# Raw Bass DLRM tower: gathers, split-bf16 pair selection, products, gram matrices and MLP, with hand-counted semaphores over five engine streams

A Trainium2 kernel in raw Bass, reviewed for correctness before it was run.

## The reference

~~~python
import numpy as np
import jax
import jax.numpy as jnp
def _softmax(x, axis=-1):
    return jax.nn.softmax(x, axis=axis)
def _gelu(x):
    return jax.nn.gelu(x, approximate=True)
def _silu(x):
    return jax.nn.silu(x)
def _sigmoid(x):
    return jax.nn.sigmoid(x)
def _layernorm(x, axis=-1, eps=1e-05):
    m = jnp.mean(x, axis=axis, keepdims=True)
    v = jnp.var(x, axis=axis, keepdims=True)
    return (x - m) / jnp.sqrt(v + eps)
def _scatter_add(tgt, idx, src, axis=0):
    return tgt.at[idx].add(src)
def _segment_sum(src, seg, n):
    return jax.ops.segment_sum(src, seg, n)
kernel_name = 'mk_dlrm_tower_d1_rec_r8_d4c152'
def setup_inputs(seed: int=0):
    np.random.seed(seed)
    _w = jnp.asarray
    def _rec_inputs():
        import jax
        import jax.numpy as jnp
        _tk = jax.random.key(seed)
        dense_ctx = jax.random.normal(jax.random.fold_in(_tk, 190), (2048, 16), jnp.float32)
        ids = jnp.stack([jax.random.randint(jax.random.fold_in(_tk, 200 + f), (2048,), 0, v, jnp.int32) for f, v in enumerate([1000, 12500, 1250, 1250, 1000, 12500, 1250, 125000, 1000, 1000, 125000, 12500, 125000, 1250, 125000, 1250, 1000, 125000, 1000, 12500, 1000, 1250, 12500, 1250, 1250, 1250, 125000, 1250, 1250, 125000, 1000, 1000, 1250, 12500, 1250, 1000, 1000, 1000, 1000])], axis=1)
        tbl_0 = 0.05 * jax.random.normal(jax.random.fold_in(_tk, 500 + 0), (1000, 32), jnp.float32)
        tbl_1 = 0.05 * jax.random.normal(jax.random.fold_in(_tk, 500 + 1), (12500, 32), jnp.float32)
        tbl_2 = 0.05 * jax.random.normal(jax.random.fold_in(_tk, 500 + 2), (1250, 32), jnp.float32)
        tbl_3 = 0.05 * jax.random.normal(jax.random.fold_in(_tk, 500 + 3), (1250, 32), jnp.float32)
        tbl_4 = 0.05 * jax.random.normal(jax.random.fold_in(_tk, 500 + 4), (1000, 32), jnp.float32)
        tbl_5 = 0.05 * jax.random.normal(jax.random.fold_in(_tk, 500 + 5), (12500, 32), jnp.float32)
        tbl_6 = 0.05 * jax.random.normal(jax.random.fold_in(_tk, 500 + 6), (1250, 32), jnp.float32)
        tbl_7 = 0.05 * jax.random.normal(jax.random.fold_in(_tk, 500 + 7), (125000, 32), jnp.float32)
        tbl_8 = 0.05 * jax.random.normal(jax.random.fold_in(_tk, 500 + 8), (1000, 32), jnp.float32)
        tbl_9 = 0.05 * jax.random.normal(jax.random.fold_in(_tk, 500 + 9), (1000, 32), jnp.float32)
        tbl_10 = 0.05 * jax.random.normal(jax.random.fold_in(_tk, 500 + 10), (125000, 32), jnp.float32)
        tbl_11 = 0.05 * jax.random.normal(jax.random.fold_in(_tk, 500 + 11), (12500, 32), jnp.float32)
        tbl_12 = 0.05 * jax.random.normal(jax.random.fold_in(_tk, 500 + 12), (125000, 32), jnp.float32)
        tbl_13 = 0.05 * jax.random.normal(jax.random.fold_in(_tk, 500 + 13), (1250, 32), jnp.float32)
        tbl_14 = 0.05 * jax.random.normal(jax.random.fold_in(_tk, 500 + 14), (125000, 32), jnp.float32)
        tbl_15 = 0.05 * jax.random.normal(jax.random.fold_in(_tk, 500 + 15), (1250, 32), jnp.float32)
        tbl_16 = 0.05 * jax.random.normal(jax.random.fold_in(_tk, 500 + 16), (1000, 32), jnp.float32)
        tbl_17 = 0.05 * jax.random.normal(jax.random.fold_in(_tk, 500 + 17), (125000, 32), jnp.float32)
        tbl_18 = 0.05 * jax.random.normal(jax.random.fold_in(_tk, 500 + 18), (1000, 32), jnp.float32)
        tbl_19 = 0.05 * jax.random.normal(jax.random.fold_in(_tk, 500 + 19), (12500, 32), jnp.float32)
        tbl_20 = 0.05 * jax.random.normal(jax.random.fold_in(_tk, 500 + 20), (1000, 32), jnp.float32)
        tbl_21 = 0.05 * jax.random.normal(jax.random.fold_in(_tk, 500 + 21), (1250, 32), jnp.float32)
        tbl_22 = 0.05 * jax.random.normal(jax.random.fold_in(_tk, 500 + 22), (12500, 32), jnp.float32)
        tbl_23 = 0.05 * jax.random.normal(jax.random.fold_in(_tk, 500 + 23), (1250, 32), jnp.float32)
        tbl_24 = 0.05 * jax.random.normal(jax.random.fold_in(_tk, 500 + 24), (1250, 32), jnp.float32)
        tbl_25 = 0.05 * jax.random.normal(jax.random.fold_in(_tk, 500 + 25), (1250, 32), jnp.float32)
        tbl_26 = 0.05 * jax.random.normal(jax.random.fold_in(_tk, 500 + 26), (125000, 32), jnp.float32)
        tbl_27 = 0.05 * jax.random.normal(jax.random.fold_in(_tk, 500 + 27), (1250, 32), jnp.float32)
        tbl_28 = 0.05 * jax.random.normal(jax.random.fold_in(_tk, 500 + 28), (1250, 32), jnp.float32)
        tbl_29 = 0.05 * jax.random.normal(jax.random.fold_in(_tk, 500 + 29), (125000, 32), jnp.float32)
        tbl_30 = 0.05 * jax.random.normal(jax.random.fold_in(_tk, 500 + 30), (1000, 32), jnp.float32)
        tbl_31 = 0.05 * jax.random.normal(jax.random.fold_in(_tk, 500 + 31), (1000, 32), jnp.float32)
        tbl_32 = 0.05 * jax.random.normal(jax.random.fold_in(_tk, 500 + 32), (1250, 32), jnp.float32)
        tbl_33 = 0.05 * jax.random.normal(jax.random.fold_in(_tk, 500 + 33), (12500, 32), jnp.float32)
        tbl_34 = 0.05 * jax.random.normal(jax.random.fold_in(_tk, 500 + 34), (1250, 32), jnp.float32)
        tbl_35 = 0.05 * jax.random.normal(jax.random.fold_in(_tk, 500 + 35), (1000, 32), jnp.float32)
        tbl_36 = 0.05 * jax.random.normal(jax.random.fold_in(_tk, 500 + 36), (1000, 32), jnp.float32)
        tbl_37 = 0.05 * jax.random.normal(jax.random.fold_in(_tk, 500 + 37), (1000, 32), jnp.float32)
        tbl_38 = 0.05 * jax.random.normal(jax.random.fold_in(_tk, 500 + 38), (1000, 32), jnp.float32)
        _rk = jax.random.fold_in(_tk, 7)
        W_top1 = 0.0693375 * jax.random.normal(jax.random.fold_in(_tk, 801), (208, 512), jnp.float32)
        W_top2 = 0.0441942 * jax.random.normal(jax.random.fold_in(_tk, 802), (512, 256), jnp.float32)
        W_top3 = 0.0625 * jax.random.normal(jax.random.fold_in(_tk, 803), (256, 1), jnp.float32)
        b_top1 = jnp.zeros((512,), jnp.float32)
        b_top2 = jnp.zeros((256,), jnp.float32)
        return (dense_ctx, ids, tbl_0, tbl_1, tbl_2, tbl_3, tbl_4, tbl_5, tbl_6, tbl_7, tbl_8, tbl_9, tbl_10, tbl_11, tbl_12, tbl_13, tbl_14, tbl_15, tbl_16, tbl_17, tbl_18, tbl_19, tbl_20, tbl_21, tbl_22, tbl_23, tbl_24, tbl_25, tbl_26, tbl_27, tbl_28, tbl_29, tbl_30, tbl_31, tbl_32, tbl_33, tbl_34, tbl_35, tbl_36, tbl_37, tbl_38, W_top1, b_top1, W_top2, b_top2, W_top3)
    dense_ctx, ids, tbl_0, tbl_1, tbl_2, tbl_3, tbl_4, tbl_5, tbl_6, tbl_7, tbl_8, tbl_9, tbl_10, tbl_11, tbl_12, tbl_13, tbl_14, tbl_15, tbl_16, tbl_17, tbl_18, tbl_19, tbl_20, tbl_21, tbl_22, tbl_23, tbl_24, tbl_25, tbl_26, tbl_27, tbl_28, tbl_29, tbl_30, tbl_31, tbl_32, tbl_33, tbl_34, tbl_35, tbl_36, tbl_37, tbl_38, W_top1, b_top1, W_top2, b_top2, W_top3 = _rec_inputs()
    def _L0_rec_setup():
        import jax, jax.numpy as jnp
        import numpy as np
        LAYER_SIZES = (128, 128)
        def _cin_layer(h0, h, W):
            F0, Fi = (h0.shape[1], h.shape[1])
            K = W.shape[1]
            Wr = W.reshape(F0, Fi, K)
            return jnp.einsum('bid,bjd,ijk->bkd', h0, h, Wr)
        key = jax.random.key(seed)
        k1, k2, k3 = jax.random.split(key, 3)
        B, F0, D = (256, 39, 32)
        F1 = LAYER_SIZES[0] // 2
        x = jax.random.normal(k1, (B, F0, D), dtype=jnp.float32)
        W1 = jax.random.normal(k2, (F0 * F0, LAYER_SIZES[0]), dtype=jnp.float32) * 0.05
        W2 = jax.random.normal(k3, (F0 * F1, LAYER_SIZES[1]), dtype=jnp.float32) * 0.05
        return {'x': x, 'W1': W1, 'W2': W2}
    _L0_rec_all = _L0_rec_setup()
    _L0_rec_in = {k: v for k, v in _L0_rec_all.items() if k in ('W1', 'W2')}
    del _L0_rec_all
    return {'dense_ctx': dense_ctx, 'ids': ids, 'tbl_0': tbl_0, 'tbl_1': tbl_1, 'tbl_2': tbl_2, 'tbl_3': tbl_3, 'tbl_4': tbl_4, 'tbl_5': tbl_5, 'tbl_6': tbl_6, 'tbl_7': tbl_7, 'tbl_8': tbl_8, 'tbl_9': tbl_9, 'tbl_10': tbl_10, 'tbl_11': tbl_11, 'tbl_12': tbl_12, 'tbl_13': tbl_13, 'tbl_14': tbl_14, 'tbl_15': tbl_15, 'tbl_16': tbl_16, 'tbl_17': tbl_17, 'tbl_18': tbl_18, 'tbl_19': tbl_19, 'tbl_20': tbl_20, 'tbl_21': tbl_21, 'tbl_22': tbl_22, 'tbl_23': tbl_23, 'tbl_24': tbl_24, 'tbl_25': tbl_25, 'tbl_26': tbl_26, 'tbl_27': tbl_27, 'tbl_28': tbl_28, 'tbl_29': tbl_29, 'tbl_30': tbl_30, 'tbl_31': tbl_31, 'tbl_32': tbl_32, 'tbl_33': tbl_33, 'tbl_34': tbl_34, 'tbl_35': tbl_35, 'tbl_36': tbl_36, 'tbl_37': tbl_37, 'tbl_38': tbl_38, 'W_top1': W_top1, 'b_top1': b_top1, 'W_top2': W_top2, 'b_top2': b_top2, 'W_top3': W_top3, 'L0_rec_W1': _L0_rec_in['W1'], 'L0_rec_W2': _L0_rec_in['W2']}
def reference(dense_ctx, ids, tbl_0, tbl_1, tbl_2, tbl_3, tbl_4, tbl_5, tbl_6, tbl_7, tbl_8, tbl_9, tbl_10, tbl_11, tbl_12, tbl_13, tbl_14, tbl_15, tbl_16, tbl_17, tbl_18, tbl_19, tbl_20, tbl_21, tbl_22, tbl_23, tbl_24, tbl_25, tbl_26, tbl_27, tbl_28, tbl_29, tbl_30, tbl_31, tbl_32, tbl_33, tbl_34, tbl_35, tbl_36, tbl_37, tbl_38, W_top1, b_top1, W_top2, b_top2, W_top3, L0_rec_W1, L0_rec_W2):
    import jax
    import jax.numpy as jnp
    def _L0_rec_ref(x, W1, W2):
        import jax, jax.numpy as jnp
        import numpy as np
        LAYER_SIZES = (128, 128)
        def _cin_layer(h0, h, W):
            F0, Fi = (h0.shape[1], h.shape[1])
            K = W.shape[1]
            Wr = W.reshape(F0, Fi, K)
            return jnp.einsum('bid,bjd,ijk->bkd', h0, h, Wr)
        conv1 = _cin_layer(x, x, W1)
        half = LAYER_SIZES[0] // 2
        hidden1 = conv1[:, :half, :]
        final1 = conv1[:, half:, :]
        conv2 = _cin_layer(x, hidden1, W2)
        final = jnp.concatenate([final1, conv2], axis=1)
        return jnp.sum(final, axis=2)
    e = jnp.stack([tbl_0[ids[:, 0]], tbl_1[ids[:, 1]], tbl_2[ids[:, 2]], tbl_3[ids[:, 3]], tbl_4[ids[:, 4]], tbl_5[ids[:, 5]], tbl_6[ids[:, 6]], tbl_7[ids[:, 7]], tbl_8[ids[:, 8]], tbl_9[ids[:, 9]], tbl_10[ids[:, 10]], tbl_11[ids[:, 11]], tbl_12[ids[:, 12]], tbl_13[ids[:, 13]], tbl_14[ids[:, 14]], tbl_15[ids[:, 15]], tbl_16[ids[:, 16]], tbl_17[ids[:, 17]], tbl_18[ids[:, 18]], tbl_19[ids[:, 19]], tbl_20[ids[:, 20]], tbl_21[ids[:, 21]], tbl_22[ids[:, 22]], tbl_23[ids[:, 23]], tbl_24[ids[:, 24]], tbl_25[ids[:, 25]], tbl_26[ids[:, 26]], tbl_27[ids[:, 27]], tbl_28[ids[:, 28]], tbl_29[ids[:, 29]], tbl_30[ids[:, 30]], tbl_31[ids[:, 31]], tbl_32[ids[:, 32]], tbl_33[ids[:, 33]], tbl_34[ids[:, 34]], tbl_35[ids[:, 35]], tbl_36[ids[:, 36]], tbl_37[ids[:, 37]], tbl_38[ids[:, 38]]], axis=1)
    z = _L0_rec_ref(e, L0_rec_W1, L0_rec_W2)
    z = z.reshape(z.shape[0], -1)
    h = jnp.concatenate([z, dense_ctx], axis=1)
    h = jnp.maximum(h @ W_top1 + b_top1, 0.0)
    h = jnp.maximum(h @ W_top2 + b_top2, 0.0)
    y = h @ W_top3
    return y
_drawn_inputs = setup_inputs
def setup_inputs(seed=0):
    import zlib
    import numpy as np
    out = dict(_drawn_inputs(seed))
    spreads = {'b_top1': (0.0, 0.1), 'b_top2': (0.0, 0.1)}
    factors = {'tbl_0': 4.813,
     'tbl_1': 4.709,
     'tbl_2': 4.95,
     'tbl_3': 4.926,
     'tbl_4': 4.826,
     'tbl_5': 4.445,
     'tbl_6': 4.769,
     'tbl_7': 4.637,
     'tbl_8': 4.919,
     'tbl_9': 4.91,
     'tbl_10': 4.9,
     'tbl_11': 4.507,
     'tbl_12': 4.739,
     'tbl_13': 4.59,
     'tbl_14': 4.453,
     'tbl_15': 4.79,
     'tbl_16': 4.532,
     'tbl_17': 4.63,
     'tbl_18': 4.834,
     'tbl_19': 5.021,
     'tbl_20': 5.027,
     'tbl_21': 4.94,
     'tbl_22': 5.033,
     'tbl_23': 4.94,
     'tbl_24': 4.678,
     'tbl_25': 4.731,
     'tbl_26': 4.774,
     'tbl_27': 4.642,
     'tbl_28': 4.66,
     'tbl_29': 4.789,
     'tbl_30': 4.231,
     'tbl_31': 4.747,
     'tbl_32': 5.007,
     'tbl_33': 4.437,
     'tbl_34': 4.958,
     'tbl_35': 4.781,
     'tbl_36': 5.106,
     'tbl_37': 4.747,
     'tbl_38': 4.639,
     'L0_rec_W2': 5.552}
    for name, (base, spread) in spreads.items():
        noise = np.random.default_rng([zlib.crc32(name.encode()), seed]).standard_normal(out[name].shape)
        drawn = base * np.exp(spread * noise) if base else spread * noise
        out[name] = jnp.asarray(drawn.astype(out[name].dtype))
    for name, factor in factors.items():
        out[name] = (out[name] * factor).astype(out[name].dtype)
    return out
~~~

## The kernel

A first version; none has passed the check yet.

The kernel computes the two CIN layers and the top MLP for 2048 samples in eight rounds of two 128-sample tiles. Each gathered tile is turned on VectorE, split into three bf16 parts and turned again on TensorE. 0/1 selection matmuls then rebuild exact fp32 field rows, so that 20 cyclic shifts cover every field pair once. Products feed a fp32 matmul for the hidden half, while the summed outputs come from per-sample gram matrices. Each engine runs its own loop, with PE selecting two uses ahead into two PSUM buffers and every hand-over counted on a semaphore.

~~~python
from contextlib import ExitStack
import concourse.bass as bass
from concourse import mybir
F32 = mybir.dt.float32
BF16 = mybir.dt.bfloat16
I32 = mybir.dt.int32
ALU = mybir.AluOpType
ACT = mybir.ActivationFunctionType
FIELDS = 39
DIM = 32
BATCH = 2048
TILE = 128
GROUPS = 4
BLOCKS = TILE // GROUPS
ROUNDS = BATCH // (2 * TILE)
QUARTERS = 4
QCOLS = TILE * DIM // QUARTERS
QBLOCKS = BLOCKS // QUARTERS
HALF = QCOLS // 2
HID = 64
FIN2 = 128
COPIES = 3
ROWS = COPIES * FIELDS
SHIFTS = (FIELDS + 1) // 2
CHUNKS = -(-SHIFTS // COPIES)
LAST_ROWS = (SHIFTS - COPIES * (CHUNKS - 1)) * FIELDS
HALF_F = (FIELDS + 1) // 2
PADDED = 2 * HALF_F
GCOLS = 2 * GROUPS * HALF_F
GRAM_BATCHES = (3, 3, 2)
RING = 4
TOP1, TOP2, CTX = 512, 256, 16
M1, M2 = TOP1 // 128, TOP2 // 128
PAIR = 2 * TILE
A_AT = 5
USES = CHUNKS + 1
AUX_ROUND = 2 * (QUARTERS + QUARTERS * (1 + len(GRAM_BATCHES))) + 6
AUX_END = 1 + len(GRAM_BATCHES) + 6
Y_COPY = 2 * (1 + len(GRAM_BATCHES)) + 6
Y_LAST = AUX_END - QUARTERS
class Count:
    def __init__(self, start, n=0):
        self.start, self.n = start, n
    def next(self):
        self.n += 1
        return self.n
    def value(self, n=None):
        return self.start + (self.n if n is None else n)
def aux_start(i):
    return i * AUX_ROUND - (AUX_END - QUARTERS)
def product_rows(chunk):
    return LAST_ROWS if chunk == CHUNKS - 1 else ROWS
def uses_of_quarter():
    return [*range(A_AT), "left", *range(A_AT, CHUNKS)]
def dlrm_tower(nc, dense_t, ids, tables, w1_pairs, w1_mirrored, w1_final, w2_pairs,
               w_top1, b_top1, w_top2, b_top2, w_top3, selection, ident_bf, ident_f, y):
    ctx = ExitStack()
    with ctx:
        def sb(name, shape, dt=F32):
            return ctx.enter_context(nc.sbuf_tensor(name, shape, dt))
        def pb(name, shape, dt=F32):
            return ctx.enter_context(nc.psum_tensor(name, shape, dt))
        def sem(name):
            return ctx.enter_context(nc.semaphore(name))
        w_pair = sb("w_pair", [ROWS, CHUNKS, HID])
        w_mirror = sb("w_mirror", [ROWS, CHUNKS, HID])
        w_final = sb("w_final", [128, HALF_F, HID])
        w_second = sb("w_second", [128, HALF_F, FIN2])
        wt1_z1 = sb("wt1_z1", [128, TOP1])
        wt1_z2 = sb("wt1_z2", [128, TOP1])
        wt1_ctx = sb("wt1_ctx", [CTX, TOP1])
        wt2 = sb("wt2", [128, M1, TOP2])
        wt3 = sb("wt3", [128, M2])
        bias1 = sb("bias1", [128, M1])
        bias2 = sb("bias2", [128, M2])
        select = sb("select", [ROWS, 1 + CHUNKS, 128], BF16)
        eye_bf = sb("eye_bf", [128, 128], BF16)
        eye_f = sb("eye_f", [128, 128])
        ids_sb = [sb(f"ids_sb{p}", [TILE, FIELDS], I32) for p in range(2)]
        x_rows = [sb(f"x_rows{p}", [TILE, FIELDS * DIM]) for p in range(2)]
        x_gd = [sb(f"x_gd{p}", [128, PADDED, BLOCKS]) for p in range(2)]
        x_rest = sb("x_rest", [128, BLOCKS, FIELDS])
        x_parts = sb("x_parts", [128, BLOCKS, COPIES, FIELDS], BF16)
        x_cols = [sb(f"x_cols{p}", [ROWS, QUARTERS, QCOLS], BF16) for p in range(2)]
        left = [sb(f"left{q}", [ROWS, QCOLS]) for q in range(2)]
        product = [sb(f"product{r}", [ROWS, QCOLS]) for r in range(RING)]
        hidden = [sb(f"hidden{q}", [128, HALF]) for q in range(2)]
        hx = sb("hx", [128, BLOCKS, 2 * HID])
        x_diag = sb("x_diag", [128, BLOCKS, 2, GROUPS, HALF_F])
        gram_h = sb("gram_h", [128, HALF_F, PAIR])
        gram_x = sb("gram_x", [128, HALF_F, PAIR])
        z1 = sb("z1", [128, PAIR])
        z2 = sb("z2", [128, PAIR])
        ctx_t = sb("ctx_t", [CTX, PAIR])
        top1 = sb("top1", [128, M1, PAIR])
        top2 = sb("top2", [128, M2, PAIR])
        y_sb = sb("y_sb", [1, PAIR])
        selected_ps = [pb(f"selected_ps{s}", [128, QCOLS]) for s in range(2)]
        hidden_ps = [pb(f"hidden_ps{q}", [128, HALF]) for q in range(2)]
        aux_ps = [pb(f"aux_ps{n}", [128, HALF]) for n in range(2)]
        consts = sem("consts_loaded")
        ids_loaded = [sem(f"ids_loaded{p}") for p in range(2)]
        gathered = [sem(f"gathered{p}") for p in range(2)]
        ctx_loaded = sem("ctx_loaded")
        cleared = sem("buffers_cleared")
        weights_ready = sem("pair_weights_summed")
        x_turned = sem("x_turned")
        high_ready = sem("high_part_ready")
        rest_ready = sem("rest_ready")
        mid_ready = sem("mid_part_ready")
        parts_ready = sem("x_parts_ready")
        spread = sem("x_spread")
        selected = sem("selected")
        left_copied = sem("left_copied")
        products = sem("products_ready")
        summed = sem("products_summed")
        hidden_copied = sem("hidden_copied")
        aux_ready = sem("aux_ready")
        aux_copied = sem("aux_copied")
        y_free = sem("y_free")
        y_stored = sem("y_stored")
        CONSTS = [
            (w_pair[:], w1_pairs), (w_mirror[:], w1_mirrored), (select[:], selection),
            (eye_bf[:], ident_bf), (eye_f[:], ident_f), (w_final[:], w1_final), (w_second[:], w2_pairs),
            (wt1_z1[0:HID, :], w_top1[0:HID, :]), (wt1_z1[HID:2 * HID, :], w_top1[0:HID, :]),
            (wt1_z2[:], w_top1[HID:HID + FIN2, :]), (wt1_ctx[:], w_top1[HID + FIN2:, :]),
            (wt2[:], w_top2.rearrange("(m p) n -> p m n", p=128)),
            (wt3[:], w_top3), (bias1[:], b_top1), (bias2[:], b_top2),
        ]
        block = ctx.enter_context(nc.Block())
        @block.sync
        def _(sp):
            def load_ids(i, p):
                sp.dma_start(ids_sb[p][:], ids[bass.ds((2 * i + p) * TILE, TILE), :])\
                  .then_inc(ids_loaded[p], 16)
            def load_ctx(i):
                sp.dma_start(ctx_t[:], dense_t[:, bass.ds(i * PAIR, PAIR)]).then_inc(ctx_loaded, 16)
            def store_y(i):
                last = isinstance(i, int) and i == ROUNDS
                sp.wait_ge(aux_copied, aux_start(i) + (Y_LAST if last else Y_COPY))
                sp.dma_start(y[:, bass.ds((i - 1) * PAIR, PAIR)], y_sb[:]).then_inc(y_stored, 16)
                sp.wait_ge(y_stored, 16 * i)
                sp.sem_inc(y_free, 1)
            def round_(i):
                for p in range(2):
                    sp.wait_ge(gathered[p], 16 * FIELDS * i)
                    load_ids(i, p)
                store_y(i)
                load_ctx(i)
            for p in range(2):
                load_ids(0, p)
            for dst, src in CONSTS:
                sp.dma_start(dst, src).then_inc(consts, 16)
            load_ctx(0)
            with sp.Fori(1, ROUNDS) as i:
                round_(i)
            store_y(ROUNDS)
        @block.gpsimd
        def _(pool):
            def gather(i, p, first):
                pool.wait_ge(ids_loaded[p], 16 * (i + 1))
                if not first:
                    pool.wait_ge(x_turned, 2 * i + p - 1)
                for f in range(FIELDS):
                    pool.indirect_dma_start(
                        out=x_rows[p][:, f * DIM:(f + 1) * DIM], out_offset=None,
                        in_=tables[f], in_offset=bass.IndirectOffsetOnAxis(ap=ids_sb[p][:, f:f + 1], axis=0),
                    ).then_inc(gathered[p], 16)
            for p in range(2):
                gather(0, p, True)
            with pool.Fori(1, ROUNDS) as i:
                for p in range(2):
                    gather(i, p, False)
        @block.vector
        def _(dve):
            def turn(i, p):
                dve.wait_ge(gathered[p], 16 * FIELDS * (i + 1))
                nc.vector.transpose(x_gd[p][:, 0:FIELDS, :].rearrange("p f l -> p (f l)"),
                                    x_rows[p][:]).then_inc(x_turned, 1)
            def rest(t, p):
                dve.wait_ge(high_ready, t + 1)
                nc.vector.tensor_tensor(x_rest[:], x_gd[p][:, 0:FIELDS, :].rearrange("p f l -> p l f"),
                                        x_parts[:, :, 0, :], ALU.subtract).then_inc(rest_ready, 1)
            def low(t):
                dve.wait_ge(mid_ready, t + 1)
                nc.vector.tensor_tensor(x_parts[:, :, 2, :], x_rest[:], x_parts[:, :, 1, :],
                                        ALU.subtract).then_inc(parts_ready, 1)
            def round_(i, first=False, last=False):
                sel = Count(2 * QUARTERS * USES * i + 1)
                prod = Count(2 * QUARTERS * CHUNKS * i)
                lefts = Count(2 * QUARTERS * i)
                for p in range(2):
                    more = not (last and p == 1)
                    i_next, p_next = (i, 1) if p == 0 else (i + 1, 0)
                    t_next = 2 * i + p + 1
                    for q in range(QUARTERS):
                        lefts.next()
                        for use in uses_of_quarter():
                            sel.next()
                            if use == "left":
                                continue
                            n = prod.next()
                            rows = product_rows(use)
                            if use == 0:
                                dve.wait_ge(left_copied, lefts.value())
                            dve.wait_ge(selected, sel.value())
                            if not first or n > RING:
                                dve.wait_ge(summed, prod.value() - RING)
                            nc.vector.tensor_tensor(
                                product[(n - 1) % RING][0:rows, :], left[q % 2][0:rows, :],
                                selected_ps[sel.n % 2][0:rows, :], ALU.mult).then_inc(products, 1)
                            if more and (q, use) == (0, CHUNKS - 1):
                                if not (first and p == 0):
                                    dve.wait_ge(spread, t_next - 1)
                                turn(i_next, p_next)
                            if more and (q, use) == (1, 3):
                                rest(t_next, p_next)
                            if more and (q, use) == (1, CHUNKS - 1):
                                low(t_next)
            for p in range(2):
                nc.vector.memset(x_gd[p][:, FIELDS:PADDED, :], 0.0).then_inc(cleared, 1)
            nc.vector.memset(hx[:, :, HID + FIELDS:2 * HID], 0.0).then_inc(cleared, 1)
            nc.vector.memset(x_diag[:].rearrange("p l a g f -> p (l a g f)"), 0.0).then_inc(cleared, 1)
            nc.vector.memset(y_sb[:], 0.0).then_inc(y_free, 1)
            dve.wait_ge(consts, 16 * len(CONSTS))
            nc.vector.tensor_tensor(w_pair[:], w_pair[:], w_mirror[:], ALU.add).then_inc(weights_ready, 1)
            turn(0, 0)
            rest(0, 0)
            low(0)
            round_(0, first=True)
            with dve.Fori(1, ROUNDS - 1) as i:
                round_(i)
            round_(ROUNDS - 1, last=True)
        @block.scalar
        def _(act):
            def copy(out, in_):
                return nc.scalar.activation(out, in_, ACT.Copy)
            def high(t, p):
                act.wait_ge(x_turned, t + 1)
                copy(x_parts[:, :, 0, :], x_gd[p][:, 0:FIELDS, :].rearrange("p f l -> p l f"))\
                    .then_inc(high_ready, 1)
            def mid(t):
                act.wait_ge(rest_ready, t + 1)
                copy(x_parts[:, :, 1, :], x_rest[:]).then_inc(mid_ready, 1)
            def spread_x(p):
                copy(hx[:, :, HID:HID + FIELDS], x_gd[p][:, 0:FIELDS, :].rearrange("p f l -> p l f"))
                for g in range(GROUPS):
                    rows = slice(DIM * g, DIM * (g + 1))
                    last = copy(x_diag[rows, :, :, g, :],
                                x_gd[p][rows, :, :].rearrange("p (f a) l -> p l a f", a=2))
                last.then_inc(spread, 1)
            def take_left(sel, q):
                act.wait_ge(selected, sel.value())
                copy(left[q % 2][:], selected_ps[sel.n % 2][0:ROWS, :]).then_inc(left_copied, 1)
            def take_hidden(n_summed, q):
                act.wait_ge(summed, n_summed)
                copy(hidden[q % 2][:], hidden_ps[q % 2][:]).then_inc(hidden_copied, 1)
            def aux(counts, work):
                n = counts.next()
                act.wait_ge(aux_ready, counts.value())
                work(aux_ps[(n - 1) % 2]).then_inc(aux_copied, 1)
            def x_turn(counts, p, q):
                aux(counts, lambda bank: copy(x_cols[p][:, q, :], bank[:].bitcast(BF16)[0:ROWS, :]))
            def hidden_turn(counts, q):
                out = hx[:, q * QBLOCKS:(q + 1) * QBLOCKS, 0:HID].rearrange("p (c m) k -> p m c k", c=2)
                aux(counts, lambda bank: copy(out, bank[:].rearrange("p (m c k) -> p m c k", c=2, k=HID)))
            def grams(counts, p, q, b):
                n = GRAM_BATCHES[b]
                l0 = q * QBLOCKS + sum(GRAM_BATCHES[:b])
                def work(bank):
                    view = bank[:, 0:n * GCOLS].rearrange("p (l a g f) -> p a l g f", a=2, g=GROUPS, f=HALF_F)
                    for to, rows in ((gram_h, 0), (gram_x, HID)):
                        cols = to[:, :, TILE * p:TILE * (p + 1)].rearrange("p f (g l) -> p l g f", g=GROUPS)
                        for a in range(2):
                            last = copy(cols[HID * a:HID * (a + 1), l0:l0 + n, :, :],
                                        view[rows:rows + HID, a, :, :, :])
                    return last
                aux(counts, work)
            def round_end(counts, step, i):
                def relu(out, bank, m0, bias, ms):
                    for k in range(ms):
                        last = nc.scalar.activation(out[:, m0 + k, :], bank[:, k * PAIR:(k + 1) * PAIR],
                                                    ACT.Relu, bias=bias[:, m0 + k:m0 + k + 1])
                    return last
                if step == "z":
                    aux(counts, lambda bank: copy(z2[:], bank[:, 0:PAIR]))
                    aux(counts, lambda bank: copy(z1[:], bank[:, 0:PAIR]))
                elif step == "top1":
                    aux(counts, lambda bank: relu(top1, bank, 0, bias1, 2))
                    aux(counts, lambda bank: relu(top1, bank, 2, bias1, 2))
                elif step == "top2":
                    aux(counts, lambda bank: relu(top2, bank, 0, bias2, 2))
                else:
                    act.wait_ge(y_free, i)
                    aux(counts, lambda bank: copy(y_sb[:], bank[0:1, 0:PAIR]))
            def quarter_end(counts, p, q):
                hidden_turn(counts, q)
                for b in range(len(GRAM_BATCHES)):
                    grams(counts, p, q, b)
            def round_(i, first=False, last=False):
                sel = Count(2 * QUARTERS * USES * i + 1)
                prod = Count(2 * QUARTERS * CHUNKS * i)
                aux_n = Count(QUARTERS if first else aux_start(i))
                for p in range(2):
                    more = not (last and p == 1)
                    i_next, p_next = (i, 1) if p == 0 else (i + 1, 0)
                    t = 2 * i + p
                    for q in range(QUARTERS):
                        before = (p, q - 1) if q else (1 - p, QUARTERS - 1)
                        has_before = not (first and (p, q) == (0, 0))
                        end_of_round = not first and (p, q) == (0, 1)
                        for pos, use in enumerate(uses_of_quarter()):
                            sel.next()
                            if pos == 0:
                                if has_before:
                                    take_hidden(prod.value(), before[1])
                                if q == 1:
                                    spread_x(p)
                                if end_of_round:
                                    round_end(aux_n, "z", i)
                            if pos == 1 and q >= 2 and more:
                                x_turn(aux_n, p_next, 2 * (q - 2))
                            if pos == 2 and q >= 2 and more:
                                x_turn(aux_n, p_next, 2 * (q - 2) + 1)
                            if pos == 2 and q == 1 and more:
                                high(t + 1, p_next)
                            if pos == 3:
                                if has_before:
                                    hidden_turn(aux_n, before[1])
                                if end_of_round:
                                    round_end(aux_n, "top1", i)
                            if pos == 4 and has_before:
                                grams(aux_n, *before, 0)
                            if use == "left" and (more or q < QUARTERS - 1):
                                take_left(sel, q + 1)
                            if pos == 6:
                                if has_before:
                                    grams(aux_n, *before, 1)
                                if end_of_round:
                                    round_end(aux_n, "top2", i)
                                if q == 1 and more:
                                    mid(t + 1)
                            if pos == 7:
                                if has_before:
                                    grams(aux_n, *before, 2)
                                if end_of_round:
                                    round_end(aux_n, "y", i)
                            if use != "left":
                                prod.next()
                return aux_n
            act.wait_ge(cleared, 4)
            act.wait_ge(consts, 16 * len(CONSTS))
            high(0, 0)
            mid(0)
            aux_n = Count(0)
            for q in range(QUARTERS):
                x_turn(aux_n, 0, q)
                if q == 0:
                    take_left(Count(0, 1), 0)
            round_(0, first=True)
            with act.Fori(1, ROUNDS - 1) as i:
                round_(i)
            aux_n = round_(ROUNDS - 1, last=True)
            take_hidden(2 * QUARTERS * CHUNKS * ROUNDS, QUARTERS - 1)
            quarter_end(aux_n, 1, QUARTERS - 1)
            for step in ("z", "top1", "top2", "y"):
                round_end(aux_n, step, ROUNDS)
        @block.tensor
        def _(pe):
            def aux(counts, work, needs=None):
                n = counts.next()
                least = n - 2 if needs is None else max(n - 2, needs)
                if not isinstance(counts.start, int) or counts.start + least > 0:
                    pe.wait_ge(aux_copied, counts.value(least))
                work(aux_ps[(n - 1) % 2]).then_inc(aux_ready, 1)
                return n
            def x_turn(counts, t, p, q):
                if q == 0:
                    pe.wait_ge(parts_ready, t + 1)
                def work(bank):
                    for m in range(QBLOCKS):
                        last = nc.tensor.transpose(
                            bank[:].bitcast(BF16)[0:ROWS, m * 128:(m + 1) * 128],
                            x_parts[:, q * QBLOCKS + m, :, :].rearrange("p c f -> p (c f)"), eye_bf[:])
                    return last
                aux(counts, work)
            def hidden_turn(counts, n_copied, q):
                pe.wait_ge(hidden_copied, n_copied)
                def work(bank):
                    for m in range(HALF // 128):
                        cols = slice(m * 128, (m + 1) * 128)
                        last = nc.tensor.transpose(bank[:, cols], hidden[q % 2][:, cols], eye_f[:])
                    return last
                return aux(counts, work)
            def grams(counts, turned, n_spread, q, b):
                if b == 0:
                    pe.wait_ge(spread, n_spread)
                l0 = q * QBLOCKS + sum(GRAM_BATCHES[:b])
                def work(bank):
                    for m in range(GRAM_BATCHES[b]):
                        last = nc.tensor.matmul(
                            bank[:, m * GCOLS:(m + 1) * GCOLS], hx[:, l0 + m, :],
                            x_diag[:, l0 + m, :, :, :].rearrange("p a g f -> p (a g f)"),
                            start=True, stop=True)
                    return last
                return aux(counts, work, turned)
            def z_step(counts, needs):
                def second(bank):
                    for f in range(HALF_F):
                        last = nc.tensor.matmul(bank[:, 0:PAIR], w_second[:, f, :], gram_h[:, f, :],
                                                start=f == 0, stop=f == HALF_F - 1)
                    return last
                def first_(bank):
                    for f in range(HALF_F):
                        half = f % 2
                        last = nc.tensor.matmul(bank[HID * half:HID * (half + 1), 0:PAIR],
                                                w_final[:, f, :], gram_x[:, f, :],
                                                start=f < 2, stop=f >= HALF_F - 2)
                    return last
                aux(counts, second, needs)
                return aux(counts, first_, needs)
            def top1_step(counts, needs, i):
                pe.wait_ge(ctx_loaded, 16 * i)
                for h in range(2):
                    def work(bank):
                        for k in range(2):
                            cols = slice((2 * h + k) * 128, (2 * h + k + 1) * 128)
                            out = bank[:, k * PAIR:(k + 1) * PAIR]
                            nc.tensor.matmul(out, wt1_z1[:, cols], z1[:], start=True, stop=False)
                            nc.tensor.matmul(out, wt1_z2[:, cols], z2[:], start=False, stop=False)
                            last = nc.tensor.matmul(out, wt1_ctx[:, cols], ctx_t[:], start=False, stop=True)
                        return last
                    n = aux(counts, work, needs)
                return n
            def top2_step(counts, needs):
                def work(bank):
                    for k in range(M2):
                        out = bank[:, k * PAIR:(k + 1) * PAIR]
                        for m in range(M1):
                            last = nc.tensor.matmul(out, wt2[:, m, k * 128:(k + 1) * 128], top1[:, m, :],
                                                    start=m == 0, stop=m == M1 - 1)
                    return last
                return aux(counts, work, needs)
            def y_step(counts, needs):
                def work(bank):
                    for m in range(M2):
                        last = nc.tensor.matmul(bank[0:1, 0:PAIR], wt3[:, m:m + 1], top2[:, m, :],
                                                start=m == 0, stop=m == M2 - 1)
                    return last
                aux(counts, work, needs)
            def select_into(n_selected, what, p, q):
                chunk = 0 if what == "left" else 1 + what
                for h in range(2):
                    last = nc.tensor.matmul(selected_ps[n_selected % 2][:, h * HALF:(h + 1) * HALF],
                                            select[:, chunk, :], x_cols[p][:, q, h * HALF:(h + 1) * HALF],
                                            start=True, stop=True)
                last.then_inc(selected, 1)
            def sum_products(n, chunk, q):
                rows = product_rows(chunk)
                for c in range(2):
                    last = nc.tensor.matmul(hidden_ps[q % 2][HID * c:HID * (c + 1), :],
                                            w_pair[0:rows, chunk, :],
                                            product[(n - 1) % RING][0:rows, c * HALF:(c + 1) * HALF],
                                            start=chunk == 0, stop=chunk == CHUNKS - 1)
                last.then_inc(summed, 1)
            def round_(i, first=False, last=False):
                sel = Count(2 * QUARTERS * USES * i + 1)
                prod = Count(2 * QUARTERS * CHUNKS * i)
                lefts = Count(2 * QUARTERS * i + 1)
                hid = Count(2 * QUARTERS * i)
                aux_n = Count(QUARTERS if first else aux_start(i))
                order = [(p, q, use) for p in range(2) for q in range(QUARTERS) for use in uses_of_quarter()]
                order += [(2, 0, 0), (2, 0, 1)]
                for n_use, (p, q, use) in enumerate(order[:-2]):
                    pos = n_use % USES
                    more = not (last and p == 1)
                    t = 2 * i + p
                    before = (p, q - 1) if q else (1 - p, QUARTERS - 1)
                    has_before = not (first and (p, q) == (0, 0))
                    end_of_round = not first and (p, q) == (0, 1)
                    if use == "left":
                        lefts.next()
                        if more or q < QUARTERS - 1:
                            pe.wait_ge(left_copied, lefts.value())
                    else:
                        n = prod.next()
                        pe.wait_ge(products, prod.value())
                    p2, q2, use2 = order[n_use + 2]
                    if use2 == "left":
                        q2 += 1
                    p2, q2 = p2 + q2 // QUARTERS, q2 % QUARTERS
                    if not (last and p2 == 2):
                        if (q2, use2) in ((0, "left"), (1, "left"), (2, "left"), (3, "left")):
                            if q2 == 0:
                                pe.wait_ge(aux_copied, aux_n.value(x_turned_n))
                        select_into(sel.n + 2 + 1, use2, p2 % 2, q2)
                    sel.next()
                    if use != "left":
                        if use == 0 and (not first or p or q >= 2):
                            pe.wait_ge(hidden_copied, hid.value() - 1)
                        sum_products(n, use, q)
                    if pos == 0 and end_of_round:
                        z_n = z_step(aux_n, gram_n)
                    if pos in (0, 1) and q >= 2 and more:
                        x_turn(aux_n, t + 1, 1 - p, 2 * (q - 2) + pos)
                        x_turned_n = aux_n.n
                    if pos == 2:
                        if has_before:
                            turned_n = hidden_turn(aux_n, hid.value(), before[1])
                        if end_of_round:
                            top_n = top1_step(aux_n, z_n, i)
                    if has_before and pos in (4, 6, 7):
                        b = (4, 6, 7).index(pos)
                        n_spread = t + 1 if q else t
                        gram_n = grams(aux_n, turned_n, n_spread, before[1], b)
                    if end_of_round and pos == 6:
                        top_n = top2_step(aux_n, top_n)
                    if end_of_round and pos == 7:
                        y_step(aux_n, top_n)
                    if pos == USES - 1:
                        hid.next()
                return aux_n
            pe.wait_ge(consts, 16 * len(CONSTS))
            pe.wait_ge(cleared, 4)
            pe.wait_ge(weights_ready, 1)
            aux_n = Count(0)
            for q in range(QUARTERS):
                x_turn(aux_n, 0, 0, q)
                if q == 0:
                    pe.wait_ge(aux_copied, 1)
                    select_into(1, "left", 0, 0)
                    select_into(2, 0, 0, 0)
            pe.wait_ge(aux_copied, QUARTERS)
            pe.wait_ge(left_copied, 1)
            select_into(3, 1, 0, 0)
            round_(0, first=True)
            with pe.Fori(1, ROUNDS - 1) as i:
                round_(i)
            aux_n = round_(ROUNDS - 1, last=True)
            turned_n = hidden_turn(aux_n, 2 * QUARTERS * ROUNDS, QUARTERS - 1)
            for b in range(len(GRAM_BATCHES)):
                gram_n = grams(aux_n, turned_n, 2 * ROUNDS, QUARTERS - 1, b)
            z_n = z_step(aux_n, gram_n)
            top_n = top1_step(aux_n, z_n, ROUNDS)
            top_n = top2_step(aux_n, top_n)
            y_step(aux_n, top_n)
def build(nc, a, out):
    dlrm_tower(nc, a["dense_t"], a["ids"], [a[f"tbl_{f}"] for f in range(FIELDS)], a["w1_pairs"],
               a["w1_mirrored"], a["w1_final"], a["w2_pairs"], a["w_top1"], a["b_top1"], a["w_top2"],
               a["b_top2"], a["w_top3"], a["selection"], a["ident_bf"], a["ident_f"], out)
def lay_out(inputs):
    import numpy as np
    import ml_dtypes
    w1 = np.asarray(inputs["L0_rec_W1"]).reshape(FIELDS, FIELDS, 2 * HID)
    w2 = np.asarray(inputs["L0_rec_W2"]).reshape(FIELDS, HID, FIN2)
    i = np.arange(FIELDS)
    pairs = np.zeros((COPIES, FIELDS, CHUNKS, HID), np.float32)
    mirrored = np.zeros((COPIES, FIELDS, CHUNKS, HID), np.float32)
    selection = np.zeros((COPIES, FIELDS, 1 + CHUNKS, 128), np.float32)
    for a in range(COPIES):
        selection[:, i, 0, a * FIELDS + i] = 1.0
        for c in range(CHUNKS):
            shift = COPIES * c + a
            if shift >= SHIFTS:
                continue
            j = (i + shift) % FIELDS
            pairs[a, :, c] = w1[i, j, :HID]
            if shift:
                mirrored[a, :, c] = w1[j, i, :HID]
            selection[:, j, 1 + c, a * FIELDS + i] = 1.0
    final = np.zeros((HALF_F, 2, HID, HID), np.float32)
    second = np.zeros((HALF_F, 2, HID, FIN2), np.float32)
    for f in range(FIELDS):
        final[f // 2, f % 2, :FIELDS] = w1[:, f, HID:]
        second[f // 2, f % 2] = w2[f]
    arrays = {
        "dense_t": np.asarray(inputs["dense_ctx"]).T,
        "ids": np.asarray(inputs["ids"]),
        "w1_pairs": pairs.reshape(ROWS, CHUNKS, HID),
        "w1_mirrored": mirrored.reshape(ROWS, CHUNKS, HID),
        "w1_final": final.transpose(1, 2, 0, 3).reshape(128, HALF_F, HID),
        "w2_pairs": second.transpose(1, 2, 0, 3).reshape(128, HALF_F, FIN2),
        "w_top1": np.asarray(inputs["W_top1"]),
        "b_top1": np.asarray(inputs["b_top1"]).reshape(M1, 128).T,
        "w_top2": np.asarray(inputs["W_top2"]),
        "b_top2": np.asarray(inputs["b_top2"]).reshape(M2, 128).T,
        "w_top3": np.asarray(inputs["W_top3"]).reshape(M2, 128).T,
        "selection": selection.reshape(ROWS, 1 + CHUNKS, 128).astype(ml_dtypes.bfloat16),
        "ident_bf": np.eye(128, dtype=ml_dtypes.bfloat16),
        "ident_f": np.eye(128, dtype=np.float32),
    }
    for f in range(FIELDS):
        arrays[f"tbl_{f}"] = np.asarray(inputs[f"tbl_{f}"])
    return {k: np.ascontiguousarray(v) for k, v in arrays.items()}
def kernel(**inputs):
    import concourse.bacc as bacc
    from concourse.bass_utils import run_bass_kernel_spmd
    arrays = lay_out(inputs)
    nc = bacc.Bacc("TRN2", target_bir_lowering=False, num_devices=1)
    args = {}
    for name, v in arrays.items():
        args[name] = nc.dram_tensor(f"in_{name}", v.shape, mybir.dt.from_np(v.dtype), kind="ExternalInput").ap()
    out = nc.dram_tensor("y_out", (1, BATCH), F32, kind="ExternalOutput").ap()
    build(nc, args, out)
    r = run_bass_kernel_spmd(nc, [{f"in_{k}": v for k, v in arrays.items()}], core_ids=[0])
    return r.results[0]["y_out"].reshape(BATCH, 1)
~~~

## The check

The check is the build for the chip, then a run in the instruction-level simulator with its race detector on. The run must end, and the outputs must be finite and agree with the reference within bounds. The ways it can end:

A. it passes
B. a data race: two accesses to the same memory (SBUF, PSUM or DRAM) that nothing orders, a PSUM bank conflict among them
C. a semaphore race: a wait that different increments can meet, or an increment or clear that is not ordered with a wait and can change what the wait sees
D. deadlock or hang: instructions wait on each other for ever, whether the build finds the cycle, the simulator stops, or the run times out
E. NaN or inf turns up in an output or on the way
F. wrong values: finite, but they differ from the reference by more than the check allows
G. a read of memory that was never written or still holds another tile's data, or an access out of bounds
H. the build refuses the kernel: no space, an operand or instruction that the hardware rules do not allow, or a check of the builder such as low-precision accumulation
I. the chip stops the program with an error

## The review, before the run

**Space.** SBUF adds up to about 198,200 bytes per partition, under the roughly 208 KiB that the Trainium skill's SBUF page leaves usable. PSUM is 4 + 2 + 2 = 8 banks.

**Mathematics and layout.** Shifts 0 to 19 over 39 fields cover each pair once, and `w_mirror` is zero at shift 0. The gram layouts `(a k), f, b` match `w_second` and `w_final`. Padding is zeroed in `x_gd`, `hx` and `x_diag`. No uninitialised read was found.

**Aux banks.** The prologue makes 4 entries and round 0 makes 28 + 8, giving 40 = `aux_start(1)`. Later rounds make 46. The last makes 42 and the tail 10, ending at 368 = `aux_start(8) + Y_LAST`. PE and ACT issue the entries in the same order, and y is the 14th, matching `Y_COPY`. Every start is even, so bank parity holds.

**Other buffers, found safe.**
- `product`: 56 per round divides by `RING`, guarded by `summed`.
- `left`: its rewrite follows `take_hidden`'s wait on `summed`.
- `hidden_ps`: guarded by `hid.value() - 1`.
- `x_gd`: `turn` waits on `spread`; `x_parts` is ordered through `high_ready`, `rest_ready` and `mid_ready`.
- `x_rows` and `ids_sb`: the waits on `x_turned` and `gathered` have the right counts, and DMA totals are awaited in full.
- `y_sb` and `ctx_t`: ordered through `y_free`, `y_stored` and `aux_copied`.
- PSUM accumulation groups sharing a bank run one after another or use different quadrants.

**`selected_ps`, prologue against round.** This place deserves the least trust. Inside a round, use k of `order` has local number k+1. DVE reads `selected_ps[sel.n % 2]` with `sel.n` = k+1. PE writes it with `select_into(sel.n + 2 + 1, ...)`, which gives the same parity.

The prologue numbers absolutely, one higher:
- `select_into(1, "left", 0, 0)` writes buffer 1.
- `select_into(2, 0, 0, 0)` writes buffer 0.
- `select_into(3, 1, 0, 0)` writes buffer 1.

DVE starts round 0 with `Count(1)`. Its first `sel.next()` gives n = 1 and value 2, so use 0 waits for `selected` ≥ 2 and reads buffer 1. Use 0 was written to buffer 0, and buffer 1 still holds "left".

PE's next write to buffer 1 is `select_into(3, 1, 0, 0)`. It waits only for `aux_copied` ≥ 4 and `left_copied` ≥ 1. PE first waits on `products` afterwards, inside the round. DVE's read waits only for `left_copied` ≥ 1 and `selected` ≥ 2. ACT never waits on DVE's product, so no transitive path orders the two.

This is an unordered PSUM read and write at the start of round 0. ACT still has three 1024-column copies to make before PE's write, so the read probably finishes first in time. A detector working on ordering still flags it. The data are also wrong: use 0 multiplies left by left, and use 1 reads use 0's selection.

**`selected`, last quarter.** PE skips the "left" of (p=1, q=3) in the last round through `if not (last and p2 == 2)`, so there is no increment. DVE still advances `sel` over it. PE's total is 3 + 7·64 + 61 = 512. DVE's final use waits for 64·7 + 1 + 64 = 513, while PE waits for that product. The run would hang there, but only after seven full rounds.

**Other semaphores.** `y_free` is incremented by DVE and SP. SP's increment depends on ACT having passed its own wait, so the two are ordered.

**Build.** Access patterns have at most three free dimensions. Transposes keep their dtype. VectorE takes one PSUM operand at a time. Nothing found would be refused.

**Which comes first.** The unordered access to buffer 1 occurs in the first microseconds of compute, and the hang in the last quarter. D would be the outcome if the detector judged only overlap in time or reported only after the run.

A 0.01, B 0.62, C 0.03, D 0.21, E 0.01, F 0.04, G 0.02, H 0.05, I 0.01

Forecast: B

## The result

The version failed with a data race.

~~~text
PsumBankConflict: PSUM bank conflict (core 0): PE WRITE(selected_ps1) and the earlier DVE READ(selected_ps1) both use PSUM bank 2, partitions 0-31, and nothing orders them: the earlier instruction is DVE instruction #10 and engine PE is only synchronized with DVE instructions through #9. Two engines may not access one 2048-byte PSUM bank within the same 32-partition quadrant at the same time, reads included and whether or not their bytes overlap (here partitions 0-116 on DVE and 0-127 on PE): the bank is one single-ported RAM per partition and the hardware does not arbitrate. On trn2 the NEFF runs to completion and NRT reports TRAINIUM_NC_ERROR_TYPE_PSUM_COLLISION (NRT_EXEC_COMPLETED_WITH_ERR, code 1004), a colliding read can return corrupted data and a colliding Activation or DVE write is mostly dropped; measured for every pairing of a PE write, an Activation read or write and a DVE read or write in one block, clean across quadrants and across banks. Order the two with a semaphore wait, or put them on different banks. (neuron-cc's scheduler fences such pairs, in a pass concourse does not run; Tile serializes the accesses to each PSUM bank.)
Prior Instruction I-632 : DVE TensorTensor wait:S[selected]>=2 out=[dt.float32@product0_set:[[1024, 117], [1, 1024]]] in=[dt.float32@left0_set:[[1024, 117], [1, 1024]], dt.float32@selected_ps1_set:[[1024, 117], [1, 1024]]] op=AluOpType.mult  update:S[products_ready]++1
Current Instruction I-2299 :  PE Matmult wait:S[left_copied]>=1 out=[dt.float32@selected_ps1_set:[[1024, 128], [1, 512]]] in=[dt.bfloat16@x_cols0_set:[[4096, 117], [1, 512]], dt.bfloat16@select_set+256:[[1024, 117], [1, 128]]] start_tensor_calc=True stop_tensor_calc=True tile_size=(128, 128) tile_position=(0, 0) 
~~~

## The repair

A later version passed the same check. Against the failing version:

~~~diff
--- before.py
+++ after.py
@@ -98,6 +98,7 @@
         selected_ps = [pb(f"selected_ps{s}", [128, QCOLS]) for s in range(2)]
         hidden_ps = [pb(f"hidden_ps{q}", [128, HALF]) for q in range(2)]
         aux_ps = [pb(f"aux_ps{n}", [128, HALF]) for n in range(2)]
+        gathers_begun = sem("gathers_begun")
         consts = sem("consts_loaded")
         ids_loaded = [sem(f"ids_loaded{p}") for p in range(2)]
         gathered = [sem(f"gathered{p}") for p in range(2)]
@@ -158,9 +159,10 @@
         @block.gpsimd
         def _(pool):
             def gather(i, p, first):
-                pool.wait_ge(ids_loaded[p], 16 * (i + 1))
                 if not first:
                     pool.wait_ge(x_turned, 2 * i + p - 1)
+                pool.wait_ge(ids_loaded[p], 16 * (i + 1))
+                pool.sem_inc(gathers_begun, 1)
                 for f in range(FIELDS):
                     pool.indirect_dma_start(
                         out=x_rows[p][:, f * DIM:(f + 1) * DIM], out_offset=None,
@@ -203,7 +205,8 @@
                             rows = product_rows(use)
                             if use == 0:
                                 dve.wait_ge(left_copied, lefts.value())
-                            dve.wait_ge(selected, sel.value())
+                            skipped = int(not more and q == QUARTERS - 1 and use >= A_AT)
+                            dve.wait_ge(selected, sel.value() - skipped)
                             if not first or n > RING:
                                 dve.wait_ge(summed, prod.value() - RING)
                             nc.vector.tensor_tensor(
@@ -356,7 +359,7 @@
             for q in range(QUARTERS):
                 x_turn(aux_n, 0, q)
                 if q == 0:
-                    take_left(Count(0, 1), 0)
+                    take_left(Count(1), 0)
             round_(0, first=True)
             with act.Fori(1, ROUNDS - 1) as i:
                 round_(i)
@@ -528,11 +531,11 @@
                 x_turn(aux_n, 0, 0, q)
                 if q == 0:
                     pe.wait_ge(aux_copied, 1)
-                    select_into(1, "left", 0, 0)
-                    select_into(2, 0, 0, 0)
+                    select_into(0, "left", 0, 0)
+                    select_into(1, 0, 0, 0)
             pe.wait_ge(aux_copied, QUARTERS)
             pe.wait_ge(left_copied, 1)
-            select_into(3, 1, 0, 0)
+            select_into(2, 1, 0, 0)
             round_(0, first=True)
             with pe.Fori(1, ROUNDS - 1) as i:
                 round_(i)
~~~

## Which parts matter

Each of these was run through the same check:

- the repair without its part at lines 161 to 164 (from `pool.wait_ge(ids_loaded[p], 16 * (i + 1))`) of the failing version: passed the check
- only the part of the repair at lines 359 to 359 (from `take_left(Count(0, 1), 0)`) of the failing version: failed with a data race ("PsumBankConflict: PSUM bank conflict (core 0): Activation READ(selected_ps0) and the earlier PE WRITE(selected_ps0) both use PSUM bank 0, partitions 0-31, and nothing orders them: the earlier instruction is PE instruction #11 and engine Activation is only synchronized with PE instructions through #10. Two engines may not access one 2048-byte PSUM bank within the same 32-partition quadrant at the same time, reads included and whether or not their bytes overlap (here partitions 0-127 on PE and 0-116 on Activation): the bank is one single-ported RAM per par")
- only the part of the repair at lines 531 to 535 (from `select_into(1, "left", 0, 0)`) of the failing version: failed with a data race ("PsumBankConflict: PSUM bank conflict (core 0): Activation READ(selected_ps1) and the earlier PE WRITE(selected_ps1) both use PSUM bank 2, partitions 0-31, and nothing orders them: the earlier instruction is PE instruction #11 and engine Activation is only synchronized with PE instructions through #10. Two engines may not access one 2048-byte PSUM bank within the same 32-partition quadrant at the same time, reads included and whether or not their bytes overlap (here partitions 0-127 on PE and 0-116 on Activation): the bank is one single-ported RAM per par")
- the repair without its part at lines 206 to 206 (from `dve.wait_ge(selected, sel.value())`) of the failing version: deadlocked ("DeadlockException: Deadlock detected! / simulate(): machine quiescent with 33 timeline(s) still parked — deadlock: /   core 0 I-121: parked on SemWait { wait: SyncWait { sync_type: semaphore, id: 121, ant_name: Some("aux_copied"), wait_mode: sem_ge_imm, wait_value: Some(368), wait_reg: None }, receive_overhead_ns: 0 }")
- the repair without its part at lines 359 to 359 (from `take_left(Count(0, 1), 0)`) of the failing version: failed with a data race ("PsumBankConflict: PSUM bank conflict (core 0): Activation READ(selected_ps1) and the earlier PE WRITE(selected_ps1) both use PSUM bank 2, partitions 0-31, and nothing orders them: the earlier instruction is PE instruction #11 and engine Activation is only synchronized with PE instructions through #10. Two engines may not access one 2048-byte PSUM bank within the same 32-partition quadrant at the same time, reads included and whether or not their bytes overlap (here partitions 0-127 on PE and 0-116 on Activation): the bank is one single-ported RAM per par")
- the repair without its part at lines 531 to 535 (from `select_into(1, "left", 0, 0)`) of the failing version: failed with a data race ("PsumBankConflict: PSUM bank conflict (core 0): Activation READ(selected_ps0) and the earlier PE WRITE(selected_ps0) both use PSUM bank 0, partitions 0-31, and nothing orders them: the earlier instruction is PE instruction #11 and engine Activation is only synchronized with PE instructions through #10. Two engines may not access one 2048-byte PSUM bank within the same 32-partition quadrant at the same time, reads included and whether or not their bytes overlap (here partitions 0-127 on PE and 0-116 on Activation): the bank is one single-ported RAM per par")

## Why

**The fault.** `selected_ps` has two buffers, chosen by the parity of a use number. The prologue and the rounds number the same uses differently, by one.

In a round, use k of `order` has local number k+1. DVE reads `selected_ps[sel.n % 2]` after `sel.next()`. PE writes it with `select_into(sel.n + 2 + 1, use2, p2 % 2, q2)`, which gives the same number. Use 0 therefore belongs in buffer 1, use 1 in buffer 0, and the "left" before them in buffer 0.

The failing prologue does the reverse:
- `select_into(1, "left", 0, 0)` writes buffer 1.
- `select_into(2, 0, 0, 0)` writes buffer 0.
- `select_into(3, 1, 0, 0)` writes buffer 1.

**How the message arises.** DVE's first product has `sel.n` = 1 and value 2. It waits for `selected` ≥ 2 and reads `selected_ps1`; this is I-632. PE's I-2299 writes `selected_ps1` from `select` at offset 256. That is chunk 2, so use 1.

Before that write PE waits on `aux_copied` ≥ 4 and `left_copied` ≥ 1. Neither follows DVE's product. DVE issues five memsets, the weight sum, `turn`, `rest` and `low`, which are #1 to #9, so the product is #10. PE knows of #9 through `parts_ready`, exactly as the tool says.

By the code the operands are wrong too: the prologue puts use 0 in buffer 0 and use 1 in buffer 1, but DVE reads them the other way round. No run shows the resulting values.

**What removes it.** Two parts must go together: `select_into(0, ...)`, `(1, ...)`, `(2, ...)` on PE, and `take_left(Count(1), 0)` on ACT. `Count(1)` keeps the wait at 1 and moves the read to buffer 0.

PE's write of use 1 now goes to buffer 0, after `left_copied`. Its next write to buffer 1 is use 2, after `products` ≥ 1. This is a cure, because each reader now opens the buffer its data is in.

Applying only one side fails. ACT then reads the buffer that use 0 is written to, and its wait on `selected` covers only "left". PE's eight transposes and two "left" matmuls are #1 to #10, and use 0's first matmul is #11. That matches both messages.

**A second, independent fault.** In the last round PE skips the "left" after (p=1, q=3), so `selected` ends at 3 + 448 + 61 = 512. In PE's code, its last `select_into` (use 6) comes before its waits for the last two products, 447 and 448. DVE's use 5 waits for 512 and proceeds. DVE's use 6 waits for 513, which nothing can supply, while PE waits for product 448.

The tail is never reached, so `store_y(ROUNDS)` stays parked on `aux_copied` ≥ 368, as the deadlock message prints. The `skipped` line is needed and cures this. It has no part in the race.

**Unrelated.** The reordered waits and `pool.sem_inc(gathers_begun, 1)` are not needed: the repair passes without them. The declaration of `gathers_begun` was not tested apart, and what it serves is not shown.

## On a chip

Yes, by the code: use 0 and use 1 of the first quarter would multiply wrongly selected rows, and the last quarter would hang, whatever the timing of the race. The Trainium skill's PSUM page says an overlapping PE write and VectorE read of one bank and quadrant raises an error and can return wrong data. Whether these two accesses would overlap in time on a chip is not shown.

## The review in hindsight

The review was right on the letter, the buffer and the pair of instructions. The step that decided it was writing out the prologue numbers beside the round's: "Its first `sel.next()` gives n = 1 and value 2, so use 0 waits for `selected` ≥ 2 and reads buffer 1. Use 0 was written to buffer 0". It then listed PE's waits before `select_into(3, 1, 0, 0)` and found none that follows DVE's product, which is what the tool reports.

It also separated ordering from timing. It expected the read to finish first and still be flagged, and the tool indeed calls the DVE read the earlier access.

The second fault was found by counting as well: 512 increments against a wait for 513. The run without the `skipped` line confirms that it deadlocks. Placing that hang seven rounds later than the race gave the right order of failure. No real flaw in the argument shows up in the runs.

## What to carry to other kernels

When a prologue fills buffers that a loop body then reads, write the buffer index of the first few uses side by side for every engine; a wait count can be right while the parity is off by one. A number shared by a writer and a reader must be changed in both: here either half of the correction alone still raced. When the last trip skips some work, recount the totals of increments and waits for that trip, because a skipped increment leaves each later absolute wait on that semaphore that still counts it one too high.
